# A change to a kernel

A Trainium2 kernel in raw Bass. Each change is traced through the code before it is run; then its result is given, and at the end why.

## The inputs

From the reference program:

~~~python
kernel_name = 'mk_gnn_preln_d2_gnn_r32_c69fe7'
~~~

The reference program's inputs, by name, type and shape:

~~~text
x: float32 [3125, 64]
src: int32 [103125]
dst: int32 [103125]
edge_weight: float32 [103125]
L0_gnn_W: float32 [64, 128]
L0_gnn_bn_gamma: float32 [64]
L0_gnn_bn_beta: float32 [64]
L0_gnn_bn_mean: float32 [64]
L0_gnn_bn_var: float32 [64]
L1_gnn_manifold_weights: float32 [11]
~~~

## The kernel

This version passes the check below. Parts that the changes do not touch are left out, as marked.

~~~python
from contextlib import ExitStack
import concourse.bass as bass
from concourse import mybir
F32 = mybir.dt.float32
F16 = mybir.dt.float16
I32 = mybir.dt.int32
I16 = mybir.dt.int16
ALU = mybir.AluOpType
ACT = mybir.ActivationFunctionType
AX = mybir.AxisListType
N = 3125
C = 64
P = 125
NJ = N // P
E = 103125
T = E // P
G = 11
SLOTS = 3
NG = T // G
BODY = NG // SLOTS
OH = 3
CHUNK = 500
BPC = CHUNK // P
CHUNKS = [(c * CHUNK, min(CHUNK, N - c * CHUNK)) for c in range(-(-N // CHUNK))]
NC = len(CHUNKS)
LAYERS = 10
UJ = 5
NQ = NJ // UJ
RESIDENT = (1, 4)
STREAMED = (NC - 1) * (NQ - len(RESIDENT))
RING = 3
LN_EPS = 1e-5
BN_EPS = 1e-5
NORM_EPS = 1e-8
W_UP = 512.0
RSQRT_MAGIC = float(0x5F3759DF)
A_HI = 2.0 ** -11
H_UP = 4096.0
UNSCALE = 1.0 / (W_UP * A_HI * H_UP)
def gnn_kernel(nc, x_d, src_d, dst_d, ew_d, w_d, gamma_d, beta_d, mean_d, var_d, mix_d, out_d):
    p_d = nc.dram_tensor("p_rows", (N, C), F32, kind="Internal").ap()
    q_d = nc.dram_tensor("q_rows", (N, C), F32, kind="Internal").ap()
    key_d = nc.dram_tensor("key_rows", (T, P), F32, kind="Internal").ap()
    adj_d = nc.dram_tensor("adjacency", (N * N + P, 1), F32, kind="Internal").ap()
    adj_rows = adj_d[0:N * N, :].rearrange("(j p d) o -> p j (d o)", p=P, d=N)
    split_d = nc.dram_tensor("split_units", (STREAMED, P, UJ * 2 * CHUNK), F16, kind="Internal").ap()
    ctx = ExitStack()
    with ctx:
        def sb(name, shape, dt):
            return ctx.enter_context(nc.sbuf_tensor(name, shape, dt))
        def sem(name):
            return ctx.enter_context(nc.semaphore(name))
        ps = [ctx.enter_context(nc.psum_tensor(f"bank{b}", [128, 512], F32)) for b in range(8)]
# ... lines 54 to 56 left out
        hh_all = sb("hh_all", [P, 4, NJ, 2 * C], F16)
        hh = [[hh_all[:, 2 * a + s] for s in range(2)] for a in range(2)]
        stage0 = sb("stage0", [P, UJ * CHUNK], F32)
        UNIT = UJ * 2 * CHUNK
        LAST = NJ * 2 * P
        n_res = (NC - 1) * len(RESIDENT)
        ARENA = (n_res + RING) * UNIT + LAST
        arena = sb("arena", [P, ARENA], F16)
# ... lines 65 to 69 left out
        at = [0]
        def carve(shape, dt):
            n = 1
            for s in shape:
                n *= s
            halves = n if dt in (F16, I16) else 2 * n
            at[0] += at[0] % 2
            v = arena[:, at[0]:at[0] + halves]
            at[0] += halves
            assert at[0] <= ARENA
            v = v if dt == F16 else v.bitcast(dt)
            if len(shape) == 2:
                v = v.rearrange("p (a b) -> p a b", b=shape[1])
            return v
        src_i = carve([T], I32)
        dst_i = carve([T], I32)
        w_up = carve([T], F32)
        src_f = carve([T], F32)
        key_f = carve([T], F32)
        to_spare = carve([T], F32)
        iota16 = carve([N + 1], I16)
        onehot = [carve([N + 1], F16) for _ in range(OH)]
        ident = carve([P], F32)
        before = carve([P], F32)
        iota_sq = carve([P], I32)
        spare_i = carve([1], I32)
        keyrow = [carve([G, P], F32) for _ in range(SLOTS)]
        equal = carve([G, P], F32)
        repeat = [carve([G, P], F32) for _ in range(SLOTS)]
        count = carve([G], F32)
        shift = carve([G], F32)
        src_x = [carve([G], I32) for _ in range(SLOTS)]
        dst_x = [carve([G], I32) for _ in range(SLOTS)]
        adj_x = [carve([G], I32) for _ in range(SLOTS)]
        src_c = [carve([G], F32) for _ in range(SLOTS)]
        w_c = [carve([G], F32) for _ in range(SLOTS)]
        w_sum = [carve([G], F32) for _ in range(SLOTS)]
        gathers_at = at[0]
        p_g = [carve([G, C], F32) for _ in range(SLOTS)]
        q_g = [carve([G, C], F32) for _ in range(SLOTS)]
        norm_s = arena[:, gathers_at:gathers_at + 2 * NJ * C].bitcast(F32).rearrange("p (j c) -> p j c", c=C)
        assert at[0] >= gathers_at + 2 * NJ * C
        messages_at = at[0]
        pre = [carve([G, C], F32) for _ in range(SLOTS)]
        msg = [carve([G, C], F32) for _ in range(SLOTS)]
        h0t = arena[:, messages_at:messages_at + 2 * N].bitcast(F32)
        assert at[0] >= messages_at + 2 * N
        msg16 = [carve([G, 2 * C], F16) for _ in range(SLOTS)]
        key_t = carve([G, P], F32)
        zeros = carve([N], F32)
        zeros16 = carve([128 + CHUNK], F16)
        norm_c = carve([NJ, C], F32)
        pq = hh_all[:, 0:2].rearrange("p a j c -> p (a j c)").bitcast(F32).rearrange("p (j c) -> p j c", c=2 * C)
        w_nat = carve([2 * C], F32)
# ... lines 124 to 129 left out
        stat = [sb(f"stat{k}", [P, NJ], F32) for k in range(4)]
# ... lines 131 to 138 left out
        edges_loaded, x_loaded, bn_loaded, mix_loaded, w_loaded = (
            sem(n) for n in ("edges_loaded", "x_loaded", "bn_loaded", "mix_loaded", "w_loaded"))
        iotas_ready, ident_ready, zeros_ready = sem("iotas_ready"), sem("ident_ready"), sem("zeros_ready")
        zero_filled = sem("zero_filled")
        key_ready, key_turned, key_t_copied, key_stored = (
            sem("key_ready"), sem("key_turned"), sem("key_t_copied"), sem("key_stored"))
        h0_ready, h0_turned, h0t_copied = sem("h0_ready"), sem("h0_turned"), sem("h0t_copied")
        w_turned, w_folded, pq_made, pq_ready, pq_stored = (
            sem("w_turned"), sem("w_folded"), sem("pq_made"), sem("pq_ready"), sem("pq_stored"))
        dve_step = sem("dve_step")
        keyrow_loaded = [sem(f"keyrow_loaded{s}") for s in range(SLOTS)]
        gathered = [sem(f"gathered{s}") for s in range(SLOTS)]
        keyrow_free, tiles_begun, groups_begun, repeat_ready, repeat_summed, prep_ready = (
            sem("keyrow_free"), sem("tiles_begun"), sem("groups_begun"), sem("repeat_ready"), sem("repeat_summed"), sem("prep_ready"))
        scattered = sem("scattered")
        pre_ready, msg_hi_ready, msg_ready = sem("pre_ready"), sem("msg_hi_ready"), sem("msg_ready")
        msg_done = sem("msg_done")
# ... lines 156 to 178 left out
        SPLITS = [(c, q, UJ * q, UJ) for c, q in units] + [(NC - 1, 0, 0, 20), (NC - 1, 1, 20, 5)]
        def split_out(c, q):
            if c == NC - 1:
                return last_adj[:, 20 * q:20 + 5 * q]
            return res[resident_of[c, q]] if (c, q) in resident_of else ring[streamed_of[c, q] % 2]
        @block.sync
        def _(sp):
            for dram, tile in ((src_d, src_i), (dst_d, dst_i), (ew_d, w_up)):
                sp.dma_start(tile, dram.rearrange("(p t) -> p t", t=T)).then_inc(edges_loaded, 16)
            sp.dma_start(z_acc[:], x_d.rearrange("(j p) c -> p j c", p=P)).then_inc(x_loaded, 16)
            sp.dma_start(w_nat[0:C, :], w_d).then_inc(w_loaded, 16)
            for k, dram in enumerate((gamma_d, beta_d, mean_d, var_d)):
                sp.dma_start(bn[:, k, :], dram.partition_broadcast(P)).then_inc(bn_loaded, 16)
            sp.dma_start(mix[:], mix_d.partition_broadcast(P)).then_inc(mix_loaded, 16)
            sp.wait_ge(key_t_copied, 3)
            sp.dma_start(key_d.rearrange("(a q) p -> q a p", q=T // G), key_t[0:T // G]).then_inc(key_stored, 16)
            sp.wait_ge(pq_ready, 1)
            sp.dma_start(p_d.rearrange("(j p) c -> p j c", p=P), pq[:, :, 0:C]).then_inc(pq_stored, 16)
            sp.dma_start(q_d.rearrange("(j p) c -> p j c", p=P), pq[:, :, C:2 * C]).then_inc(pq_stored, 16)
            sp.wait_ge(zeros_ready, 1)
            for j in range(NJ):
                sp.dma_start(adj_rows[:, j, :], zeros).then_inc(zero_filled, 16)
            sp.wait_ge(key_stored, 16)
            key_flat = key_d.rearrange("t p -> (t p)")
            with sp.Fori(0, BODY) as i:
                for s in range(SLOTS):
                    sp.wait_ge(keyrow_free, i * SLOTS + (s + 1))
                    sp.dma_start(keyrow[s].rearrange("p a b -> p (a b)"),
                                 key_flat[bass.ds((i * SLOTS + s) * (G * P), G * P)].partition_broadcast(P)
                                 ).then_inc(keyrow_loaded[s], 16)
            sp.wait_ge(scattered, 16 * T + 16)
            sp.wait_ge(hh_ready, NC)
            for k, (c, q, j0, nj) in enumerate(SPLITS):
                d0, nd = CHUNKS[c]
                if k >= 2:
                    sp.wait_ge(stage_free, k - 1)
                sp.dma_start(stage[k % 2][:, 0:nj * nd].rearrange("p (j d) -> p j d", d=nd),
                             adj_rows[:, j0:j0 + nj, d0:d0 + nd]).then_inc(adj_loaded[k % 2], 16)
# ... lines 217 to 227 left out
        def _(pool):
            nc.gpsimd.iota(iota16, pattern=[[1, N + 1]], base=0, channel_multiplier=0).then_inc(iotas_ready, 1)
            nc.gpsimd.iota(iota_sq, pattern=[[1, P]], base=0, channel_multiplier=-1).then_inc(iotas_ready, 1)
            nc.gpsimd.iota(spare_i, pattern=[[1, 1]], base=N * N, channel_multiplier=1).then_inc(iotas_ready, 1)
            nc.gpsimd.iota(iota_fold, pattern=[[1, C]], base=0, channel_multiplier=-1).then_inc(iotas_ready, 1)
            pool.sem_inc(tiles_begun, 2 * G)
            pool.wait_ge(zeros_ready, 1)
            nc.gpsimd.dma_start(adj_d[N * N:N * N + P, :], zeros[:, 0:1]).then_inc(scattered, 16)
            pool.wait_ge(pq_stored, 32)
            pool.wait_ge(zero_filled, 16 * NJ)
            def group(i, s):
                pool.wait_ge(prep_ready, i * SLOTS + (s + 1))
                pool.sem_inc(groups_begun, 1)
                for k in range(G):
                    t = i * (SLOTS * G) + (s * G + k)
                    nc.gpsimd.indirect_dma_start(
                        out=p_g[s][:, k, :], out_offset=None, in_=p_d,
                        in_offset=bass.IndirectOffsetOnAxis(ap=src_x[s][:, k:k + 1], axis=0)).then_inc(gathered[s], 16)
                    nc.gpsimd.indirect_dma_start(
                        out=q_g[s][:, k, :], out_offset=None, in_=q_d,
                        in_offset=bass.IndirectOffsetOnAxis(ap=dst_x[s][:, k:k + 1], axis=0)).then_inc(gathered[s], 16)
                    pool.wait_ge(scattered, t * 16 + 16)
                    pool.sem_inc(tiles_begun, 1)
                    nc.gpsimd.indirect_dma_start(
                        out=adj_d, out_offset=bass.IndirectOffsetOnAxis(ap=adj_x[s][:, k:k + 1], axis=0),
                        in_=w_sum[s][:, k:k + 1], in_offset=None, compute_op=ALU.add).then_inc(scattered, 16)
            with nc.gpsimd.Fori(0, BODY) as i:
                for s in range(SLOTS):
                    group(i, s)
        @block.scalar
        def _(act):
            def message(i, s):
                act.wait_ge(pre_ready, i * SLOTS + (s + 1))
                nc.scalar.activation(msg[s], pre[s], ACT.Silu).then_inc(msg_done, 1)
                act.wait_ge(msg_done, i * SLOTS + (s + 1))
                nc.scalar.activation(msg16[s][:, :, 0:C], msg[s], ACT.Copy).then_inc(msg_hi_ready, 1)
            with nc.scalar.Fori(0, BODY) as i:
                for s in range(SLOTS):
                    message(i, s)
            act.wait_ge(out0_ready, 1)
            for c, (d0, nd) in enumerate(CHUNKS):
                if c >= 2:
                    act.wait_ge(out0_turned, c - 1)
                nc.scalar.activation(halves_sb[c % 2][:, 0:nd], ps[c][:, 0:nd], ACT.Copy).then_inc(out0_copied, 1)
            act.wait_ge(h1_ready, 1)
# ... lines 273 to 311 left out
        def _(dve):
            done = [0]
            def link(ins):
                done[0] += 1
                ins.then_inc(dve_step, 1)
                dve.wait_ge(dve_step, done[0])
# ... lines 318 to 344 left out
            nc.vector.tensor_scalar(before, iota_sq, 0.0, None, ALU.is_lt)
# ... lines 346 to 348 left out
            dve.sem_inc(ident_ready, 1)
            dve.wait_ge(edges_loaded, 48)
            link(nc.vector.tensor_copy(src_f, src_i))
            link(nc.vector.scalar_tensor_tensor(out=key_f, in0=src_f, scalar=float(N), in1=dst_i,
                                                op0=ALU.mult, op1=ALU.add))
            dve.sem_inc(key_ready, 1)
            link(nc.vector.tensor_scalar(w_up, w_up, W_UP, None, ALU.mult))
            link(nc.vector.tensor_copy(stat[0][:, 0:1], spare_i))
            link(nc.vector.tensor_scalar(to_spare, key_f, -1.0, stat[0][:, 0:1], ALU.mult, ALU.add))
            for k in range(3):
                na = min(4, G - 4 * k)
                dve.wait_ge(key_turned, k + 1)
                nc.vector.tensor_copy(key_t[0:T // G, 4 * k:4 * k + na, :],
                                      ps[k][0:T // G, 0:na * P].rearrange("q (a p) -> q a p", p=P)
                                      ).then_inc(key_t_copied, 1)
# ... lines 364 to 385 left out
            dve.sem_inc(pq_ready, 1)
            PREP, USE = 9, 1
            base0 = done[0]
            def prep(g, slot_turn, s, step0):
                step = [0]
                def did(ins):
                    step[0] += 1
                    ins.then_inc(dve_step, 1)
                    dve.wait_ge(dve_step, step0 + step[0])
                cols = bass.ds(g * G, G)
                dve.wait_ge(tiles_begun, g * G + 1)
                did(nc.vector.tensor_copy(w_c[s], w_up[:, cols]))
                dve.wait_ge(keyrow_loaded[s], slot_turn * 16 + 16)
                did(nc.vector.tensor_tensor(equal, keyrow[s], key_f[:, cols].unsqueeze(2).to_broadcast([P, G, P]),
                                            ALU.is_equal))
                dve.sem_inc(keyrow_free, 1)
                did(nc.vector.tensor_tensor(repeat[s], equal, before.unsqueeze(1).to_broadcast([P, G, P]), ALU.mult))
                dve.sem_inc(repeat_ready, 1)
                did(nc.vector.tensor_reduce(out=count, in_=repeat[s], axis=AX.X, op=ALU.add))
                did(nc.vector.scalar_tensor_tensor(out=shift, in0=count, scalar=1.0, in1=to_spare[:, cols],
                                                   op0=ALU.min, op1=ALU.mult))
                nc.vector.tensor_copy(src_x[s], src_i[:, cols])
                nc.vector.tensor_copy(dst_x[s], dst_i[:, cols])
                did(nc.vector.tensor_copy(src_c[s], src_f[:, cols]))
                did(nc.vector.tensor_tensor(adj_x[s], shift, key_f[:, cols], ALU.add))
                dve.wait_ge(repeat_summed, g + 1)
                did(nc.vector.tensor_tensor(w_sum[s], w_c[s], ps[7][0:P, 0:G], ALU.add))
                dve.sem_inc(prep_ready, 1)
                assert step[0] == PREP - 1
            def use(g, slot_turn, s, step0):
                dve.wait_ge(gathered[s], slot_turn * (32 * G) + 32 * G)
                nc.vector.tensor_tensor(pre[s], p_g[s], q_g[s], ALU.add).then_inc(pre_ready, 1)
                for k in range(G):
                    t = g * G + k
                    if k == OH:
                        dve.wait_ge(msg_hi_ready, g + 1)
                        nc.vector.tensor_tensor(msg16[s][:, :, C:2 * C], msg[s], msg16[s][:, :, 0:C],
                                                ALU.subtract).then_inc(msg_ready, 1)
                    dve.wait_ge(onehot_free, t + 1)
                    nc.vector.tensor_scalar(onehot[(s * G + k) % OH], iota16, src_c[s][:, k:k + 1], None,
                                            ALU.is_equal).then_inc(onehot_ready, 1)
            S = PREP - 1
            prep(0, 0, 0, base0)
# ... lines 429 to 466 left out
            STEPS = 17
# ... lines 468 to 477 left out
                        def did(ins):
                            step[0] += 1
                            ins.then_inc(dve_step, 1)
                            dve.wait_ge(dve_step, i * (2 * NC * STEPS) + (base1 + kk * STEPS + step[0]))
# ... lines 482 to 512 left out
        def _(pe):
            pe.wait_ge(ident_ready, 1)
            pe.wait_ge(key_ready, 1)
            for k in range(3):
                for a in range(4 * k, min(4 * k + 4, G)):
                    last = nc.tensor.transpose(ps[k][0:T // G, (a % 4) * P:(a % 4 + 1) * P],
                                               key_f[:, a * (T // G):(a + 1) * (T // G)], ident)
                last.then_inc(key_turned, 1)
            pe.wait_ge(w_loaded, 16)
            for h in range(2):
                last = nc.tensor.transpose(ps[3][0:C, h * C:(h + 1) * C], w_nat[0:C, h * C:(h + 1) * C],
# ... lines 524 to 547 left out
            def sum_repeats(g, s):
                pe.wait_ge(repeat_ready, g + 1)
                for k in range(G):
                    last = nc.tensor.matmul(ps[7][0:P, k:k + 1], repeat[s][:, k, :], w_c[s][:, k:k + 1],
                                            start=True, stop=True)
                last.then_inc(repeat_summed, 1)
            def add_messages(g, s):
                pe.wait_ge(msg_ready, g + 1)
                for k in range(G):
                    pe.wait_ge(onehot_ready, g * G + (k + 1))
                    for c, (d0, nd) in enumerate(CHUNKS):
                        last = nc.tensor.matmul(ps[c][:, 0:nd], msg16[s][:, k, :],
                                                onehot[(s * G + k) % OH][:, d0:d0 + nd], start=False, stop=False)
                    last.then_inc(onehot_free, 1)
            sum_repeats(0, 0)
            with nc.tensor.Fori(0, BODY - 1) as i:
                for s in range(SLOTS):
                    sum_repeats(i * SLOTS + (s + 1), (s + 1) % SLOTS)
                    add_messages(i * SLOTS + s, s)
            for s in range(SLOTS):
                g = (BODY - 1) * SLOTS + s
                if g + 1 < NG:
                    sum_repeats(g + 1, (s + 1) % SLOTS)
                add_messages(g, s)
            for c, (d0, nd) in enumerate(CHUNKS):
                last = nc.tensor.matmul(ps[c][:, 0:nd], zeros16[:, 0:128], zeros16[:, 128:128 + nd],
                                        start=False, stop=True)
            last.then_inc(out0_ready, 1)
            for c, (d0, nd) in enumerate(CHUNKS):
                pe.wait_ge(out0_copied, c + 1)
# ... lines 578 to 583 left out
            def turn(c, k, b):
                pe.wait_ge(bank_free, k + (NC + 1))
                for u in range(CHUNKS[c][1] // P):
                    last = nc.tensor.matmul(ps[TURN[c]][0:P, u * C:(u + 1) * C], halves_sb[b][:, u * P:(u + 1) * P],
                                            fold[:], start=True, stop=True)
                last.then_inc(turned, 1)
            with nc.tensor.Fori(0, LAYERS // 2) as i:
                for half in range(2):
                    for c, (d0, nd) in enumerate(CHUNKS):
# ... lines 593 to 595 left out
                        for j in range(NJ):
# ... lines 597 to 615 left out
                            if j == 12 and c > 0:
                                turn(c - 1, k - 1, (kk - 1) % 2)
                        last.then_inc(product_ready, 1)
                    turn(NC - 1, k, kk % 2)
ACC = [0, 1, 2, 0, 1, 2, 3]
TURN = [4, 5, 6, 4, 5, 6, 7]
_INS = ['x', 'src', 'dst', 'edge_weight', 'L0_gnn_W', 'L0_gnn_bn_gamma', 'L0_gnn_bn_beta', 'L0_gnn_bn_mean',
        'L0_gnn_bn_var', 'L1_gnn_manifold_weights']
def kernel(**inputs):
# ... lines 625 to 630 left out
    for name in _INS:
        a = _np.ascontiguousarray(inputs[name])
        arrays[f"in_{name}_dram"] = a
        args.append(nc.dram_tensor(f"in_{name}_dram", a.shape, _mybir.dt.from_np(a.dtype), kind="ExternalInput").ap())
    args.append(nc.dram_tensor("out_0_dram", (N, C), _mybir.dt.float32, kind="ExternalOutput").ap())
# ... lines 636 to 639 left out
~~~

## The check

Each version is built for the chip and then run in the instruction-level simulator with its race detector on. The run must end, and the outputs must be finite and agree with the reference within bounds. A version can fail by a data race, a semaphore race, a deadlock, NaN or inf, wrong values, a read of memory that it has not written, or a refusal by the build. The simulator fills memory that was never written with NaN and refuses most reads of bytes that still belong to an earlier tile.

## Change 1, to the kernel above

~~~diff
--- before.py
+++ after.py
@@ -19,6 +19,12 @@
 NG = T // G
 BODY = NG // SLOTS
 OH = 3
+BUNDLES = [tuple(range(k, min(k + 2, G))) for k in range(0, G, 2)]
+NB = len(BUNDLES)
+PIECES = [(0, 6), (6, G)]
+WINDOW = P
+TROWS = T // G
+Q_UP = 256.0
 CHUNK = 500
 BPC = CHUNK // P
 CHUNKS = [(c * CHUNK, min(CHUNK, N - c * CHUNK)) for c in range(-(-N // CHUNK))]
@@ -39,9 +45,10 @@
 UNSCALE = 1.0 / (W_UP * A_HI * H_UP)
 def gnn_kernel(nc, x_d, src_d, dst_d, ew_d, w_d, gamma_d, beta_d, mean_d, var_d, mix_d, out_d):
     p_d = nc.dram_tensor("p_rows", (N, C), F32, kind="Internal").ap()
-    q_d = nc.dram_tensor("q_rows", (N, C), F32, kind="Internal").ap()
+    q_d = nc.dram_tensor("q_rows", (N + 1, C), F32, kind="Internal").ap()
+    q16_d = nc.dram_tensor("q_halves", (N, 2 * C), F16, kind="Internal").ap()
     key_d = nc.dram_tensor("key_rows", (T, P), F32, kind="Internal").ap()
-    adj_d = nc.dram_tensor("adjacency", (N * N + P, 1), F32, kind="Internal").ap()
+    adj_d = nc.dram_tensor("adjacency", (N * N + 2 * P, 1), F32, kind="Internal").ap()
     adj_rows = adj_d[0:N * N, :].rearrange("(j p d) o -> p j (d o)", p=P, d=N)
     split_d = nc.dram_tensor("split_units", (STREAMED, P, UJ * 2 * CHUNK), F16, kind="Internal").ap()
     ctx = ExitStack()
@@ -81,45 +88,61 @@
             if len(shape) == 2:
                 v = v.rearrange("p (a b) -> p a b", b=shape[1])
             return v
-        src_i = carve([T], I32)
-        dst_i = carve([T], I32)
+        src_f = carve([T], F32)
+        dst_f = carve([T], F32)
         w_up = carve([T], F32)
-        src_f = carve([T], F32)
         key_f = carve([T], F32)
         to_spare = carve([T], F32)
+        in_window = carve([T], F32)
+        cols = carve([T], F32)
+        q_index = carve([T], I32)
+        w16 = carve([T, 2], F16)
+        window_node = carve([NG], F32)
+        first_node = carve([NG], F32)
+        first_i = carve([NG], I32)
+        outside = carve([NG], I32)
         iota16 = carve([N + 1], I16)
         onehot = [carve([N + 1], F16) for _ in range(OH)]
         ident = carve([P], F32)
-        before = carve([P], F32)
+        ones = carve([P], F32)
+        before = carve([2, P], F16)
         iota_sq = carve([P], I32)
         spare_i = carve([1], I32)
+        spare_f = carve([1], F32)
+        row_f = carve([1], F32)
+        rows_at = at[0]
         keyrow = [carve([G, P], F32) for _ in range(SLOTS)]
-        equal = carve([G, P], F32)
-        repeat = [carve([G, P], F32) for _ in range(SLOTS)]
+        dstrow = [carve([G, P], I32) for _ in range(SLOTS)]
+        rows = [arena[:, rows_at + k * 2 * G * P:rows_at + (k + 1) * 2 * G * P].bitcast(F32)
+                .rearrange("p (a b) -> p a b", b=P) for k in range(6)]
+        src_row_i, dst_row_i, w_row, src_row, dst_row, key_row = rows
+        src_row_i, dst_row_i = src_row_i.bitcast(I32), dst_row_i.bitcast(I32)
+        pick_dst = [carve([G, P], F16) for _ in range(SLOTS)]
+        REP = sum((2 * len(b) - 1) * P for b in BUNDLES)
+        repeat = [carve([REP], F16) for _ in range(SLOTS)]
         count = carve([G], F32)
         shift = carve([G], F32)
         src_x = [carve([G], I32) for _ in range(SLOTS)]
-        dst_x = [carve([G], I32) for _ in range(SLOTS)]
+        q_x = carve([G], I32)
         adj_x = [carve([G], I32) for _ in range(SLOTS)]
         src_c = [carve([G], F32) for _ in range(SLOTS)]
-        w_c = [carve([G], F32) for _ in range(SLOTS)]
+        key_c = carve([G], F32)
+        node_c = carve([1], F32)
+        w16_c = [carve([G, 2], F16) for _ in range(SLOTS)]
         w_sum = [carve([G], F32) for _ in range(SLOTS)]
+        q_window = [carve([2 * C], F16) for _ in range(SLOTS)]
         gathers_at = at[0]
         p_g = [carve([G, C], F32) for _ in range(SLOTS)]
-        q_g = [carve([G, C], F32) for _ in range(SLOTS)]
+        msg = [carve([G, C], F32) for _ in range(SLOTS)]
         norm_s = arena[:, gathers_at:gathers_at + 2 * NJ * C].bitcast(F32).rearrange("p (j c) -> p j c", c=C)
-        assert at[0] >= gathers_at + 2 * NJ * C
-        messages_at = at[0]
-        pre = [carve([G, C], F32) for _ in range(SLOTS)]
-        msg = [carve([G, C], F32) for _ in range(SLOTS)]
-        h0t = arena[:, messages_at:messages_at + 2 * N].bitcast(F32)
-        assert at[0] >= messages_at + 2 * N
+        h0t = arena[:, gathers_at:gathers_at + 2 * N].bitcast(F32)
+        assert at[0] >= gathers_at + 2 * N
         msg16 = [carve([G, 2 * C], F16) for _ in range(SLOTS)]
-        key_t = carve([G, P], F32)
         zeros = carve([N], F32)
         zeros16 = carve([128 + CHUNK], F16)
         norm_c = carve([NJ, C], F32)
         pq = hh_all[:, 0:2].rearrange("p a j c -> p (a j c)").bitcast(F32).rearrange("p (j c) -> p j c", c=2 * C)
+        q16 = hh_all[:, 2]
         w_nat = carve([2 * C], F32)
         w_t = carve([2 * C], F32)
         w_fold = carve([2 * C], F32)
@@ -140,16 +163,20 @@
             sem(n) for n in ("edges_loaded", "x_loaded", "bn_loaded", "mix_loaded", "w_loaded"))
         iotas_ready, ident_ready, zeros_ready = sem("iotas_ready"), sem("ident_ready"), sem("zeros_ready")
         zero_filled = sem("zero_filled")
-        key_ready, key_turned, key_t_copied, key_stored = (
-            sem("key_ready"), sem("key_turned"), sem("key_t_copied"), sem("key_stored"))
+        key_ready, rows_turned, columns_copied, columns_ready, key_stored = (
+            sem(n) for n in ("key_ready", "rows_turned", "columns_copied", "columns_ready", "key_stored"))
+        firsts_ready, firsts_spread, inside_ready, inside_summed, windows_ready = (
+            sem(n) for n in ("firsts_ready", "firsts_spread", "inside_ready", "inside_summed", "windows_ready"))
+        window_made, window_out = sem("window_made"), sem("window_out")
+        q_ready, q_step, q_landed = sem("q_ready"), sem("q_step"), sem("q_landed")
         h0_ready, h0_turned, h0t_copied = sem("h0_ready"), sem("h0_turned"), sem("h0t_copied")
         w_turned, w_folded, pq_made, pq_ready, pq_stored = (
             sem("w_turned"), sem("w_folded"), sem("pq_made"), sem("pq_ready"), sem("pq_stored"))
         dve_step = sem("dve_step")
         keyrow_loaded = [sem(f"keyrow_loaded{s}") for s in range(SLOTS)]
         gathered = [sem(f"gathered{s}") for s in range(SLOTS)]
-        keyrow_free, tiles_begun, groups_begun, repeat_ready, repeat_summed, prep_ready = (
-            sem("keyrow_free"), sem("tiles_begun"), sem("groups_begun"), sem("repeat_ready"), sem("repeat_summed"), sem("prep_ready"))
+        keyrow_free, bundles_begun, groups_begun, repeat_ready, repeat_summed, prep_ready = (
+            sem("keyrow_free"), sem("bundles_begun"), sem("groups_begun"), sem("repeat_ready"), sem("repeat_summed"), sem("prep_ready"))
         scattered = sem("scattered")
         pre_ready, msg_hi_ready, msg_ready = sem("pre_ready"), sem("msg_hi_ready"), sem("msg_ready")
         msg_done = sem("msg_done")
@@ -183,29 +210,40 @@
             return res[resident_of[c, q]] if (c, q) in resident_of else ring[streamed_of[c, q] % 2]
         @block.sync
         def _(sp):
-            for dram, tile in ((src_d, src_i), (dst_d, dst_i), (ew_d, w_up)):
-                sp.dma_start(tile, dram.rearrange("(p t) -> p t", t=T)).then_inc(edges_loaded, 16)
             sp.dma_start(z_acc[:], x_d.rearrange("(j p) c -> p j c", p=P)).then_inc(x_loaded, 16)
+            for dram, tile in ((src_d, src_row_i), (dst_d, dst_row_i), (ew_d, w_row)):
+                sp.dma_start(tile[0:TROWS], dram.rearrange("(a q p) -> q a p", q=TROWS, p=P)
+                             ).then_inc(edges_loaded, 16)
             sp.dma_start(w_nat[0:C, :], w_d).then_inc(w_loaded, 16)
             for k, dram in enumerate((gamma_d, beta_d, mean_d, var_d)):
                 sp.dma_start(bn[:, k, :], dram.partition_broadcast(P)).then_inc(bn_loaded, 16)
             sp.dma_start(mix[:], mix_d.partition_broadcast(P)).then_inc(mix_loaded, 16)
-            sp.wait_ge(key_t_copied, 3)
-            sp.dma_start(key_d.rearrange("(a q) p -> q a p", q=T // G), key_t[0:T // G]).then_inc(key_stored, 16)
+            sp.wait_ge(key_ready, 1)
+            sp.dma_start(key_d.rearrange("(a q) p -> q a p", q=TROWS), key_row[0:TROWS]).then_inc(key_stored, 16)
             sp.wait_ge(pq_ready, 1)
             sp.dma_start(p_d.rearrange("(j p) c -> p j c", p=P), pq[:, :, 0:C]).then_inc(pq_stored, 16)
-            sp.dma_start(q_d.rearrange("(j p) c -> p j c", p=P), pq[:, :, C:2 * C]).then_inc(pq_stored, 16)
+            sp.dma_start(q_d[0:N, :].rearrange("(j p) c -> p j c", p=P), pq[:, :, C:2 * C]).then_inc(pq_stored, 16)
             sp.wait_ge(zeros_ready, 1)
-            for j in range(NJ):
-                sp.dma_start(adj_rows[:, j, :], zeros).then_inc(zero_filled, 16)
+            sp.dma_start(q_d[N:N + 1, :], zeros[0:1, 0:C]).then_inc(pq_stored, 16)
+            sp.dma_start(q16_d.rearrange("(j p) c -> p j c", p=P), q16).then_inc(pq_stored, 16)
+            sp.wait_ge(pq_stored, 64)
             sp.wait_ge(key_stored, 16)
+            sp.wait_ge(columns_ready, 1)
+            sp.wait_ge(windows_ready, 1)
             key_flat = key_d.rearrange("t p -> (t p)")
             with sp.Fori(0, BODY) as i:
                 for s in range(SLOTS):
-                    sp.wait_ge(keyrow_free, i * SLOTS + (s + 1))
+                    g = i * SLOTS + s
+                    node = sp.value_load(first_i[0:1, bass.ds(g, 1)], min_val=0, max_val=N - WINDOW)
+                    sp.wait_ge(keyrow_free, g + 1)
                     sp.dma_start(keyrow[s].rearrange("p a b -> p (a b)"),
-                                 key_flat[bass.ds((i * SLOTS + s) * (G * P), G * P)].partition_broadcast(P)
+                                 key_flat[bass.ds(g * (G * P), G * P)].partition_broadcast(P)
                                  ).then_inc(keyrow_loaded[s], 16)
+                    sp.dma_start(dstrow[s].rearrange("p a b -> p (a b)"),
+                                 dst_d[bass.ds(g * (G * P), G * P)].partition_broadcast(P)
+                                 ).then_inc(keyrow_loaded[s], 16)
+                    sp.wait_ge(window_out, g * 2 + 2)
+                    sp.dma_start(q_window[s], q16_d[bass.ds(node, WINDOW), :]).then_inc(keyrow_loaded[s], 16)
             sp.wait_ge(scattered, 16 * T + 16)
             sp.wait_ge(hh_ready, NC)
             for k, (c, q, j0, nj) in enumerate(SPLITS):
@@ -230,40 +268,78 @@
             nc.gpsimd.iota(iota_sq, pattern=[[1, P]], base=0, channel_multiplier=-1).then_inc(iotas_ready, 1)
             nc.gpsimd.iota(spare_i, pattern=[[1, 1]], base=N * N, channel_multiplier=1).then_inc(iotas_ready, 1)
             nc.gpsimd.iota(iota_fold, pattern=[[1, C]], base=0, channel_multiplier=-1).then_inc(iotas_ready, 1)
-            pool.sem_inc(tiles_begun, 2 * G)
+            pool.sem_inc(bundles_begun, 2 * NB)
             pool.wait_ge(zeros_ready, 1)
-            nc.gpsimd.dma_start(adj_d[N * N:N * N + P, :], zeros[:, 0:1]).then_inc(scattered, 16)
-            pool.wait_ge(pq_stored, 32)
+            nc.gpsimd.dma_start(adj_d[N * N:N * N + 2 * P, :].rearrange("(p a) o -> p (a o)", a=2), zeros[:, 0:2]
+                                ).then_inc(scattered, 16)
+            pool.wait_ge(pq_stored, 64)
+            pool.wait_ge(windows_ready, 1)
             pool.wait_ge(zero_filled, 16 * NJ)
             def group(i, s):
                 pool.wait_ge(prep_ready, i * SLOTS + (s + 1))
                 pool.sem_inc(groups_begun, 1)
-                for k in range(G):
-                    t = i * (SLOTS * G) + (s * G + k)
-                    nc.gpsimd.indirect_dma_start(
-                        out=p_g[s][:, k, :], out_offset=None, in_=p_d,
-                        in_offset=bass.IndirectOffsetOnAxis(ap=src_x[s][:, k:k + 1], axis=0)).then_inc(gathered[s], 16)
-                    nc.gpsimd.indirect_dma_start(
-                        out=q_g[s][:, k, :], out_offset=None, in_=q_d,
-                        in_offset=bass.IndirectOffsetOnAxis(ap=dst_x[s][:, k:k + 1], axis=0)).then_inc(gathered[s], 16)
-                    pool.wait_ge(scattered, t * 16 + 16)
-                    pool.sem_inc(tiles_begun, 1)
-                    nc.gpsimd.indirect_dma_start(
-                        out=adj_d, out_offset=bass.IndirectOffsetOnAxis(ap=adj_x[s][:, k:k + 1], axis=0),
-                        in_=w_sum[s][:, k:k + 1], in_offset=None, compute_op=ALU.add).then_inc(scattered, 16)
+                for bundle in BUNDLES:
+                    for k in bundle:
+                        nc.gpsimd.indirect_dma_start(
+                            out=p_g[s][:, k, :], out_offset=None, in_=p_d,
+                            in_offset=bass.IndirectOffsetOnAxis(ap=src_x[s][:, k:k + 1], axis=0)
+                        ).then_inc(gathered[s], 16)
+                    pool.wait_ge(scattered, i * (SLOTS * G * 16) + (s * G + bundle[0]) * 16 + 16)
+                    pool.sem_inc(bundles_begun, 1)
+                    for k in bundle:
+                        nc.gpsimd.indirect_dma_start(
+                            out=adj_d, out_offset=bass.IndirectOffsetOnAxis(ap=adj_x[s][:, k:k + 1], axis=0),
+                            in_=w_sum[s][:, k:k + 1], in_offset=None, compute_op=ALU.add).then_inc(scattered, 16)
+                g = i * SLOTS + s
+                some_outside = pool.value_load(outside[0:1, bass.ds(g, 1)], min_val=0, max_val=G * P)
+                with pool.If(some_outside > 0):
+                    nc.gpsimd.tensor_copy(q_x, q_index[:, bass.ds(g * G, G)]).then_inc(q_step, 1)
+                    pool.wait_ge(q_step, 1)
+                    pool.sem_clear(q_step)
+                    pool.wait_ge(gathered[s], i * (16 * G) + 16 * G)
+                    pool.sem_inc(groups_begun, 1)
+                    for k in range(G):
+                        nc.gpsimd.indirect_dma_start(
+                            out=p_g[s][:, k, :], out_offset=None, in_=q_d,
+                            in_offset=bass.IndirectOffsetOnAxis(ap=q_x[:, k:k + 1], axis=0),
+                            compute_op=ALU.add).then_inc(q_landed, 16)
+                    pool.wait_ge(q_landed, 16 * G)
+                    pool.sem_clear(q_landed)
+                pool.sem_inc(q_ready, 1)
             with nc.gpsimd.Fori(0, BODY) as i:
                 for s in range(SLOTS):
                     group(i, s)
         @block.scalar
         def _(act):
-            def message(i, s):
-                act.wait_ge(pre_ready, i * SLOTS + (s + 1))
-                nc.scalar.activation(msg[s], pre[s], ACT.Silu).then_inc(msg_done, 1)
-                act.wait_ge(msg_done, i * SLOTS + (s + 1))
+            act.sem_inc(window_out, 2 * SLOTS)
+            act.wait_ge(zeros_ready, 1)
+            for j in range(NJ):
+                nc.scalar.dma_start(adj_rows[:, j, :], zeros).then_inc(zero_filled, 16)
+            def window_rows(g, s, piece):
+                k0, k1 = PIECES[piece]
+                act.wait_ge(window_made, g * 2 + (piece + 1))
+                nc.scalar.activation(msg[s][:, k0:k1, :],
+                                     ps[7][0:P, 0:(k1 - k0) * C].rearrange("p (k c) -> p k c", c=C),
+                                     ACT.Copy, scale=1.0 / Q_UP).then_inc(window_out, 1)
+            def message(g, s):
+                act.wait_ge(pre_ready, g + 1)
+                nc.scalar.activation(msg[s], msg[s], ACT.Silu).then_inc(msg_done, 1)
+                act.wait_ge(msg_done, g + 1)
                 nc.scalar.activation(msg16[s][:, :, 0:C], msg[s], ACT.Copy).then_inc(msg_hi_ready, 1)
-            with nc.scalar.Fori(0, BODY) as i:
+            window_rows(0, 0, 0)
+            window_rows(0, 0, 1)
+            with nc.scalar.Fori(0, BODY - 1) as i:
                 for s in range(SLOTS):
-                    message(i, s)
+                    window_rows(i * SLOTS + (s + 1), (s + 1) % SLOTS, 0)
+                    message(i * SLOTS + s, s)
+                    window_rows(i * SLOTS + (s + 1), (s + 1) % SLOTS, 1)
+            for s in range(SLOTS):
+                g = (BODY - 1) * SLOTS + s
+                if g + 1 < NG:
+                    window_rows(g + 1, (s + 1) % SLOTS, 0)
+                message(g, s)
+                if g + 1 < NG:
+                    window_rows(g + 1, (s + 1) % SLOTS, 1)
             act.wait_ge(out0_ready, 1)
             for c, (d0, nd) in enumerate(CHUNKS):
                 if c >= 2:
@@ -342,25 +418,57 @@
             layernorm_relu(z_acc[:], norm_c, norm_s).then_inc(h0_ready, 1)
             dve.wait_ge(iotas_ready, 4)
             link(nc.vector.tensor_scalar(ident, iota_sq, 0.0, None, ALU.is_equal))
-            nc.vector.tensor_scalar(before, iota_sq, 0.0, None, ALU.is_lt)
+            nc.vector.memset(ones, 1.0)
+            nc.vector.memset(before[:, 0, :], 1.0)
+            nc.vector.tensor_scalar(before[:, 1, :], iota_sq, 0.0, None, ALU.is_lt)
+            link(nc.vector.tensor_copy(spare_f, spare_i))
+            nc.vector.tensor_scalar(row_f, spare_f, -float(N * N), None, ALU.add)
             nc.vector.tensor_scalar(fold_b, iota_fold, -float(C), None, ALU.is_equal)
             link(nc.vector.tensor_scalar(fold[:], iota_fold, 0.0, None, ALU.is_equal))
             link(nc.vector.tensor_tensor(fold[:], fold[:], fold_b, ALU.add))
             dve.sem_inc(ident_ready, 1)
             dve.wait_ge(edges_loaded, 48)
-            link(nc.vector.tensor_copy(src_f, src_i))
-            link(nc.vector.scalar_tensor_tensor(out=key_f, in0=src_f, scalar=float(N), in1=dst_i,
+            nc.vector.tensor_copy(dst_row[0:TROWS], dst_row_i[0:TROWS])
+            link(nc.vector.tensor_copy(src_row[0:TROWS], src_row_i[0:TROWS]))
+            link(nc.vector.scalar_tensor_tensor(
+                out=key_row[0:TROWS].rearrange("q a p -> q (a p)"),
+                in0=src_row[0:TROWS].rearrange("q a p -> q (a p)"), scalar=float(N),
+                in1=dst_row[0:TROWS].rearrange("q a p -> q (a p)"), op0=ALU.mult, op1=ALU.add))
+            dve.sem_inc(key_ready, 1)
+            for n, column in enumerate((src_f, dst_f, w_up)):
+                for half, (a0, a1) in enumerate(((0, 6), (6, G))):
+                    dve.wait_ge(rows_turned, 2 * n + half + 1)
+                    nc.vector.tensor_copy(column[:, a0 * TROWS:a1 * TROWS],
+                                          ps[2 * (n % 2) + half][0:P, 0:(a1 - a0) * TROWS]
+                                          ).then_inc(columns_copied, 1)
+            dve.wait_ge(columns_copied, 6)
+            link(nc.vector.scalar_tensor_tensor(out=key_f, in0=src_f, scalar=float(N), in1=dst_f,
                                                 op0=ALU.mult, op1=ALU.add))
-            dve.sem_inc(key_ready, 1)
+            dve.sem_inc(columns_ready, 1)
             link(nc.vector.tensor_scalar(w_up, w_up, W_UP, None, ALU.mult))
-            link(nc.vector.tensor_copy(stat[0][:, 0:1], spare_i))
-            link(nc.vector.tensor_scalar(to_spare, key_f, -1.0, stat[0][:, 0:1], ALU.mult, ALU.add))
-            for k in range(3):
-                na = min(4, G - 4 * k)
-                dve.wait_ge(key_turned, k + 1)
-                nc.vector.tensor_copy(key_t[0:T // G, 4 * k:4 * k + na, :],
-                                      ps[k][0:T // G, 0:na * P].rearrange("q (a p) -> q a p", p=P)
-                                      ).then_inc(key_t_copied, 1)
+            link(nc.vector.tensor_copy(w16[:, :, 0], w_up))
+            link(nc.vector.tensor_tensor(w16[:, :, 1], w_up, w16[:, :, 0], ALU.subtract))
+            link(nc.vector.tensor_scalar(to_spare, key_f, -1.0, spare_f, ALU.mult, ALU.add))
+            second = to_spare.rearrange("p (g k) -> p g k", k=G)[:, :, 1:G:2]
+            link(nc.vector.tensor_scalar(second, second, float(P), None, ALU.add))
+            dve.wait_ge(firsts_spread, 1)
+            link(nc.vector.tensor_scalar(first_node, ps[4][0:P, 0:NG], float(N - WINDOW), None, ALU.min))
+            nc.vector.tensor_copy(first_i, first_node)
+            nc.vector.tensor_scalar(window_node, first_node, row_f, None, ALU.add)
+            grouped = (lambda v: v.rearrange("p (g k) -> p g k", k=G))
+            link(nc.vector.tensor_tensor(grouped(cols), grouped(dst_f),
+                                         first_node.unsqueeze(2).to_broadcast([P, NG, G]), ALU.subtract))
+            link(nc.vector.tensor_scalar(in_window, cols, 0.0, None, ALU.is_ge))
+            link(nc.vector.scalar_tensor_tensor(out=in_window, in0=cols, scalar=float(WINDOW), in1=in_window,
+                                                op0=ALU.is_lt, op1=ALU.mult))
+            link(nc.vector.tensor_scalar(cols, dst_f, -1.0, float(N), ALU.mult, ALU.add))
+            link(nc.vector.tensor_tensor(cols, cols, in_window, ALU.mult))
+            link(nc.vector.tensor_tensor(q_index, cols, dst_f, ALU.add))
+            link(nc.vector.tensor_reduce(out=first_node, in_=grouped(in_window), axis=AX.X, op=ALU.add))
+            dve.sem_inc(inside_ready, 1)
+            dve.wait_ge(inside_summed, 1)
+            link(nc.vector.tensor_scalar(outside, ps[5][0:P, 0:NG], -1.0, float(G * P), ALU.mult, ALU.add))
+            dve.sem_inc(windows_ready, 1)
             dve.wait_ge(bn_loaded, 64)
             link(nc.vector.tensor_scalar(bias, bn[:, 3, :], BN_EPS, None, ALU.add))
             rsqrt(link, inv, bn[:, 3, :], bias)
@@ -383,8 +491,11 @@
                                         bias.unsqueeze(1).to_broadcast([P, nj, C]), ALU.add)
                 link(nc.vector.tensor_copy(pq[:, d0 // P:d0 // P + nj, C:2 * C], got[:, :, C:2 * C]))
                 dve.sem_inc(pq_copied, 1)
+            link(nc.vector.tensor_scalar(q16[:, :, 0:C], pq[:, :, C:2 * C], Q_UP, None, ALU.mult))
+            link(nc.vector.scalar_tensor_tensor(out=q16[:, :, C:2 * C], in0=pq[:, :, C:2 * C], scalar=Q_UP,
+                                                in1=q16[:, :, 0:C], op0=ALU.mult, op1=ALU.subtract))
             dve.sem_inc(pq_ready, 1)
-            PREP, USE = 9, 1
+            STEPS0 = 6
             base0 = done[0]
             def prep(g, slot_turn, s, step0):
                 step = [0]
@@ -392,29 +503,42 @@
                     step[0] += 1
                     ins.then_inc(dve_step, 1)
                     dve.wait_ge(dve_step, step0 + step[0])
-                cols = bass.ds(g * G, G)
-                dve.wait_ge(tiles_begun, g * G + 1)
-                did(nc.vector.tensor_copy(w_c[s], w_up[:, cols]))
-                dve.wait_ge(keyrow_loaded[s], slot_turn * 16 + 16)
-                did(nc.vector.tensor_tensor(equal, keyrow[s], key_f[:, cols].unsqueeze(2).to_broadcast([P, G, P]),
-                                            ALU.is_equal))
+                own = bass.ds(g * G, G)
+                dve.wait_ge(bundles_begun, g * NB + 1)
+                nc.vector.tensor_copy(w16_c[s], w16[:, own, :])
+                nc.vector.tensor_copy(src_x[s], src_f[:, own])
+                nc.vector.tensor_copy(src_c[s], src_f[:, own])
+                nc.vector.tensor_copy(node_c, window_node[:, bass.ds(g, 1)])
+                did(nc.vector.tensor_copy(key_c, key_f[:, own]))
+                dve.wait_ge(keyrow_loaded[s], slot_turn * 48 + 48)
+                at = 0
+                for bundle in BUNDLES:
+                    for n, k in enumerate(bundle):
+                        w = (n + 1) * P
+                        nc.vector.scalar_tensor_tensor(
+                            out=repeat[s][:, at:at + w],
+                            in0=keyrow[s][:, bundle[0]:k + 1, :].rearrange("p a b -> p (a b)"),
+                            scalar=key_c[:, k:k + 1],
+                            in1=before[:, 1 - n:2, :].rearrange("p a b -> p (a b)"),
+                            op0=ALU.is_equal, op1=ALU.mult, accum_out=count[:, k:k + 1])
+                        at += w
+                did(nc.vector.tensor_scalar(pick_dst[s], dstrow[s], node_c, None, ALU.is_equal))
                 dve.sem_inc(keyrow_free, 1)
-                did(nc.vector.tensor_tensor(repeat[s], equal, before.unsqueeze(1).to_broadcast([P, G, P]), ALU.mult))
                 dve.sem_inc(repeat_ready, 1)
-                did(nc.vector.tensor_reduce(out=count, in_=repeat[s], axis=AX.X, op=ALU.add))
-                did(nc.vector.scalar_tensor_tensor(out=shift, in0=count, scalar=1.0, in1=to_spare[:, cols],
+                did(nc.vector.scalar_tensor_tensor(out=shift, in0=count, scalar=1.0, in1=to_spare[:, own],
                                                    op0=ALU.min, op1=ALU.mult))
-                nc.vector.tensor_copy(src_x[s], src_i[:, cols])
-                nc.vector.tensor_copy(dst_x[s], dst_i[:, cols])
-                did(nc.vector.tensor_copy(src_c[s], src_f[:, cols]))
-                did(nc.vector.tensor_tensor(adj_x[s], shift, key_f[:, cols], ALU.add))
+                did(nc.vector.tensor_tensor(adj_x[s], shift, key_f[:, own], ALU.add))
                 dve.wait_ge(repeat_summed, g + 1)
-                did(nc.vector.tensor_tensor(w_sum[s], w_c[s], ps[7][0:P, 0:G], ALU.add))
+                later = ps[7][0:P, REP_AT:REP_AT + 2 * G].rearrange("p (k h) -> p k h", h=2)
+                did(nc.vector.tensor_reduce(out=shift, in_=later, axis=AX.X, op=ALU.add))
+                did(nc.vector.tensor_tensor(w_sum[s], w_up[:, own], shift, ALU.add))
                 dve.sem_inc(prep_ready, 1)
-                assert step[0] == PREP - 1
+                assert step[0] == STEPS0
             def use(g, slot_turn, s, step0):
-                dve.wait_ge(gathered[s], slot_turn * (32 * G) + 32 * G)
-                nc.vector.tensor_tensor(pre[s], p_g[s], q_g[s], ALU.add).then_inc(pre_ready, 1)
+                dve.wait_ge(gathered[s], slot_turn * (16 * G) + 16 * G)
+                dve.wait_ge(q_ready, g + 1)
+                dve.wait_ge(window_out, g * 2 + (2 + 2 * SLOTS))
+                nc.vector.tensor_tensor(msg[s], p_g[s], msg[s], ALU.add).then_inc(pre_ready, 1)
                 for k in range(G):
                     t = g * G + k
                     if k == OH:
@@ -424,7 +548,7 @@
                     dve.wait_ge(onehot_free, t + 1)
                     nc.vector.tensor_scalar(onehot[(s * G + k) % OH], iota16, src_c[s][:, k:k + 1], None,
                                             ALU.is_equal).then_inc(onehot_ready, 1)
-            S = PREP - 1
+            S = STEPS0
             prep(0, 0, 0, base0)
             with nc.vector.Fori(0, BODY - 1) as i:
                 for s in range(SLOTS):
@@ -513,11 +637,20 @@
         def _(pe):
             pe.wait_ge(ident_ready, 1)
             pe.wait_ge(key_ready, 1)
-            for k in range(3):
-                for a in range(4 * k, min(4 * k + 4, G)):
-                    last = nc.tensor.transpose(ps[k][0:T // G, (a % 4) * P:(a % 4 + 1) * P],
-                                               key_f[:, a * (T // G):(a + 1) * (T // G)], ident)
-                last.then_inc(key_turned, 1)
+            for n, row in enumerate((src_row, dst_row, w_row)):
+                for half, (a0, a1) in enumerate(((0, 6), (6, G))):
+                    if n == 2:
+                        pe.wait_ge(columns_copied, half + 1)
+                    for a in range(a0, a1):
+                        last = nc.tensor.transpose(ps[2 * (n % 2) + half][0:P, (a - a0) * TROWS:(a - a0 + 1) * TROWS],
+                                                   row[0:TROWS, a, :], ident[0:TROWS, 0:TROWS])
+                    last.then_inc(rows_turned, 1)
+            pe.wait_ge(columns_ready, 1)
+            nc.tensor.matmul(ps[4][0:P, 0:NG], ones[0:1, :], dst_f[0:1, 0:T:G], start=True,
+                             stop=True).then_inc(firsts_spread, 1)
+            pe.wait_ge(inside_ready, 1)
+            nc.tensor.matmul(ps[5][0:P, 0:NG], ones, first_node, start=True, stop=True).then_inc(inside_summed, 1)
+            pe.wait_ge(windows_ready, 1)
             pe.wait_ge(w_loaded, 16)
             for h in range(2):
                 last = nc.tensor.transpose(ps[3][0:C, h * C:(h + 1) * C], w_nat[0:C, h * C:(h + 1) * C],
@@ -547,28 +680,57 @@
             pe.sem_inc(onehot_free, OH)
             def sum_repeats(g, s):
                 pe.wait_ge(repeat_ready, g + 1)
-                for k in range(G):
-                    last = nc.tensor.matmul(ps[7][0:P, k:k + 1], repeat[s][:, k, :], w_c[s][:, k:k + 1],
-                                            start=True, stop=True)
+                at = 0
+                for bundle in BUNDLES:
+                    starts = []
+                    for n in range(len(bundle)):
+                        starts.append(at)
+                        at += (n + 1) * P
+                    for m, k in enumerate(bundle):
+                        for n in range(m, len(bundle)):
+                            last = nc.tensor.matmul(
+                                ps[7][0:P, REP_AT + 2 * k:REP_AT + 2 * k + 2],
+                                repeat[s][:, starts[n] + m * P:starts[n] + (m + 1) * P],
+                                w16_c[s][:, bundle[n], :], start=(n == m), stop=(n == len(bundle) - 1))
                 last.then_inc(repeat_summed, 1)
-            def add_messages(g, s):
+            def window_rows(g, s, piece):
+                k0, k1 = PIECES[piece]
+                for k in range(k0, k1):
+                    for h in range(2):
+                        last = nc.tensor.matmul(ps[7][0:P, (k - k0) * C:(k - k0 + 1) * C], pick_dst[s][:, k, :],
+                                                q_window[s][:, h * C:(h + 1) * C], start=(h == 0), stop=(h == 1))
+                last.then_inc(window_made, 1)
+            def second_piece(g, s):
+                pe.wait_ge(window_out, g * 2 + (1 + 2 * SLOTS))
+                pe.wait_ge(prep_ready, g + 1)
+                window_rows(g, s, 1)
+            def add_messages(g, s, tiles):
                 pe.wait_ge(msg_ready, g + 1)
-                for k in range(G):
+                for k in tiles:
                     pe.wait_ge(onehot_ready, g * G + (k + 1))
                     for c, (d0, nd) in enumerate(CHUNKS):
                         last = nc.tensor.matmul(ps[c][:, 0:nd], msg16[s][:, k, :],
                                                 onehot[(s * G + k) % OH][:, d0:d0 + nd], start=False, stop=False)
                     last.then_inc(onehot_free, 1)
+            def group(g, s, last_group):
+                n = (s + 1) % SLOTS
+                if not last_group:
+                    pe.wait_ge(window_out, g * 2 + (2 + 2 * SLOTS))
+                    sum_repeats(g + 1, n)
+                    window_rows(g + 1, n, 0)
+                add_messages(g, s, range(0, 6))
+                if not last_group:
+                    second_piece(g + 1, n)
+                add_messages(g, s, range(6, G))
             sum_repeats(0, 0)
+            window_rows(0, 0, 0)
+            second_piece(0, 0)
             with nc.tensor.Fori(0, BODY - 1) as i:
                 for s in range(SLOTS):
-                    sum_repeats(i * SLOTS + (s + 1), (s + 1) % SLOTS)
-                    add_messages(i * SLOTS + s, s)
+                    group(i * SLOTS + s, s, False)
             for s in range(SLOTS):
                 g = (BODY - 1) * SLOTS + s
-                if g + 1 < NG:
-                    sum_repeats(g + 1, (s + 1) % SLOTS)
-                add_messages(g, s)
+                group(g, s, g + 1 == NG)
             for c, (d0, nd) in enumerate(CHUNKS):
                 last = nc.tensor.matmul(ps[c][:, 0:nd], zeros16[:, 0:128], zeros16[:, 128:128 + nd],
                                         start=False, stop=True)
@@ -617,6 +779,7 @@
                                 turn(c - 1, k - 1, (kk - 1) % 2)
                         last.then_inc(product_ready, 1)
                     turn(NC - 1, k, kk % 2)
+REP_AT = 400
 ACC = [0, 1, 2, 0, 1, 2, 3]
 TURN = [4, 5, 6, 4, 5, 6, 7]
 _INS = ['x', 'src', 'dst', 'edge_weight', 'L0_gnn_W', 'L0_gnn_bn_gamma', 'L0_gnn_bn_beta', 'L0_gnn_bn_mean',
~~~

### Trace

1. Hunks in order.
- Constants: `BUNDLES` (five pairs and one single, `NB` = 6), `PIECES`, `WINDOW` = 125, `TROWS` = 75, `Q_UP`.
- DRAM: `q_d` gains a row, `q16_d` is new, `adj_d` has 2P spare rows.
- Arena: new index, window, `dstrow`, `pick_dst` and `q_window` tiles; `rows` overlays `keyrow`/`dstrow`; `norm_s` and `h0t` both start at `gathers_at`; `pre`, `q_g` and `key_t` go.
- Semaphores: `window_made`, `window_out`, `q_ready`, `q_step`, `q_landed`, `bundles_begun`, `columns_*` and others.
- SP: row loads, key store, per-group window loads.
- Pool: scatters in bundles, conditional q accumulate.
- ACT: zero fill, `window_rows`, `message` in place on `msg`.
- DVE: columns, windows, `q16`, new `prep` with `STEPS0 = 6`, new `use`.
- PE: row transposes in banks 0–3, matmuls in banks 4 and 5, window rows and repeat sums sharing bank 7, `REP_AT = 400`.

2. Does the arena fit? The tiles through `outside` take 15450 halves, `onehot` ends at 27954, and the small tiles end at 28960. `keyrow` and `dstrow` end at 45460, `pick_dst` with padding at 49588, and `repeat` (3 × 2000) at 55588. `q_window` ends at 56392, `p_g` and `msg` at 64840, `msg16` at 69064, `zeros` at 75314, `zeros16` at 75942, `norm_c` at 79142, and the three `w_` tiles at 79910. `ARENA` is 15 × 5000 + 6250 = 81250. That leaves 1340 halves (2680 bytes) for the tiles carved in the lines left out; `carve` asserts the bound, and the unseen sizes are not guessed.

3. Overlays. `rows` spans 6 × 2750 = 16500 halves, exactly `keyrow` plus `dstrow`. SP overwrites them only after `sp.wait_ge(key_stored, 16)` and `columns_ready`; the latter follows all six column copies, hence all transposes. `norm_s` is finished at `h0_ready`, and `h0t` is built from the turned result. Pool reaches `p_g` after `pq_stored` 64, and ACT reaches `msg[0]` after `window_made`, which PE increments after its h0t matmuls.

4. Edge layout. The load `(a q p) -> q a p` and the transposes put edge t·125 + p, with t = a·75 + q, at `[p, t]`. `key_d` rows and the `dst_d` slice at g·1375 use the same order. In bank use, n = 2 returns to banks 0 and 1 only after `columns_copied` reaches 1 and 2.

5. Bundle arithmetic. For pair (0,1), `repeat` holds P then 2P columns; the n = 1 part compares tile 0 under all ones and tile 1 under the triangle. PE adds n = 0 and n = 1 into tile 0's two columns, then n = 1 into tile 1's. Can the two scatters of a pair, now in flight together, hit one address? A later duplicate moves to N²+p, or N²+P+p for odd k through `second`, so the real indices differ. The next bundle waits for the full earlier count, for example 16·2 + 16 = 48 for bundle 1 of group 0. The indices are disjoint.

6. Slot reuse. `bundles_begun` starts at 12. `prep(3)` waits for 19, so group 1's first bundle has passed `scattered` ≥ 192: the zero DMA plus all eleven group 0 scatters. `adj_x[0]` and `w_sum[0]` are free. `q_window[0]` for g = 3 waits for `window_out` 8 = 6 + group 0's two pieces. `gathered[s]` grows by 176 a turn, as both its waits expect.

7. Conditional path. Could `q_step` race? `q_step` is incremented, waited in full and cleared inside Pool's own sequence. `wait_ge(gathered[s], ...)` precedes the accumulates into `p_g`, and `q_ready` follows `q_landed` 176; DVE waits on `q_ready`. Index N reads the zero row stored under `pq_stored`. `groups_begun` has no printed waiter, so its variable count meets no printed wait.

8. DVE steps. `did` is called for `key_c`, `pick_dst`, `shift`, `adj_x`, the reduce and `w_sum`: six, matching `STEPS0`. `first_node` is rewritten by a linked reduce after its earlier readers.

9. Deadlock run. For g = 0, PE does sums 1 and piece 0 of group 1, then waits for `msg_ready` 1. DVE finishes `prep(1)`, then `use(0)` needs `window_out` 8, which prologue pieces 0 and 1 supply. ACT takes piece 0 of 1, message 0, then piece 1 of 1; PE makes piece 1 after tiles 0–5. The `use` loop itself is left out in part. A middle trip shifts every count uniformly; the last group skips the next-group work on PE and ACT alike. No cycle appears.

10. Bank 7 by bytes. Piece 0 uses columns 0–383, piece 1 columns 0–319, sums 400–421. Do the window matmuls' `start` flags spoil the sums? The Trainium skill's PSUM page says `first_mm` clears bits over the bank, not data, and the sums are complete by then. The values survive.

11. Bank 7 by engine. In `group`, PE runs `sum_repeats(g + 1, n)`, whose last matmul does `last.then_inc(repeat_summed, 1)`, and at once `window_rows(g + 1, n, 0)`: twelve matmuls into `ps[7][0:P, 0:384]`. DVE in `prep(g + 1)` leaves `dve.wait_ge(repeat_summed, g + 1)` on that same increment and reads `ps[7][0:P, REP_AT:REP_AT + 2 * G]`. What orders the read against the twelve writes? `pe.wait_ge(prep_ready, g + 1)` stands only in `second_piece`, after piece 0. `window_out` at the head of `group` concerns the preceding group's pieces. For the prologue: `repeat_summed` = 1 releases DVE while PE writes columns 0–383 with no wait. The same occurs on each later trip.

12. Do different columns excuse it? The PSUM page states that a TensorE write and a VectorE read of one bank and quadrant collide even at disjoint columns, and that reads against reads do too. Both cover partitions 0–124, all four quadrants. ACT's piece 0 read, released by `window_made`, is also unordered with the DVE reduce. The `prep_ready` wait closes only piece 1.

13. Weighing. Values, counts and slots trace cleanly. The standing fault is bank 7: PE's first-piece writes, and ACT's read of them, have no order with the DVE reduce of the repeat sums, from group 0 on. It is a conflict by bank rather than by byte, so if the detector compares bytes only, the version would pass. The forecast is a data race reported as a PSUM bank conflict, with moderate confidence.

Verdict before the run: it fails with a data race (chance of passing: 42 in 100).

### Result

The version failed with a data race.

~~~text
PsumBankConflict: PSUM bank conflict (core 0): DVE READ(bank7) and the earlier PE WRITE(bank7) both use PSUM bank 7, partitions 0-31, and nothing orders them: the earlier instruction is PE instruction #122 and engine DVE is only synchronized with PE instructions through #110.
Prior Instruction I-3658 :  PE Matmult out=[dt.float32@bank7_set+320:[[512, 125], [1, 64]]] in=[dt.float16@arena_set+56072:[[81250, 125], [1, 64]], dt.float16@arena_set+46085:[[81250, 125], [1, 125]]] start_tensor_calc=False stop_tensor_calc=True tile_size=(128, 128) tile_position=(0, 0)  update:S[window_made]++1
Current Instruction I-1573 : DVE TensorReduce wait:S[repeat_summed]>=1 out=[dt.float32@arena_set+27805:[[40625, 125], [1, 11]]] in=[dt.float32@bank7_set+400:[[512, 125], [2, 11], [1, 2]]] op=AluOpType.add axis=AxisListType.X  update:S[dve_step]++1
~~~

## Trying a fix

Step 11 found this. PE instruction #122 writes `bank7` columns 320–383, tile 5 of piece 0; DVE's TensorReduce at column 400 is synchronized only through #110, the last repeat sum. All twelve first-piece matmuls need the `prep_ready` wait, so it belongs in `window_rows`.

~~~diff
--- before.py
+++ after.py
@@ -696,4 +696,5 @@
             def window_rows(g, s, piece):
                 k0, k1 = PIECES[piece]
+                pe.wait_ge(prep_ready, g + 1)
                 for k in range(k0, k1):
                     for h in range(2):
@@ -703,5 +704,4 @@
             def second_piece(g, s):
                 pe.wait_ge(window_out, g * 2 + (1 + 2 * SLOTS))
-                pe.wait_ge(prep_ready, g + 1)
                 window_rows(g, s, 1)
             def add_messages(g, s, tiles):
~~~

Both pieces now follow the linked DVE reduce, and ACT's read follows through `window_made`. The new risk is a cycle: `prep(g + 1)` needs only repeat sums already issued, older scatters and window pieces up to group g - 2, so none appears if the left-out loop likely puts that prep before `use(g)`, as the old second-piece wait already demanded. Paired scatters in flight and values not yet reached remain the larger doubt. Chance of passing: 80 in 100.

The patched version passed the check.

The pass confirms the added order and that it brings no deadlock; the patched version was not run on a chip. The patch cures the fault: both pieces now wait for `prep_ready`. It orders slightly more than the bank needs, because that count also follows the `w_sum` add, and gives up the overlap of piece 0 with the end of `prep`. The forecast's order of `prep(g + 1)` before `use(g)` rested on left-out lines. No other printed place needs the same mend.

## Why change 1 failed

The deciding rule is in the Trainium skill's PSUM page: two engines that access one bank and quadrant at the same time collide whichever columns they touch, so a wait has to order accesses by bank and quadrant.

In the first kernel the same wait on `repeat_summed` was safe. Only `sum_repeats` wrote bank 7 in that loop, and its next call waited for a `repeat_ready` that DVE raises after the read.

On a chip (not run) an overlap would raise `PSUM_COLLISION` and mostly return wrong data to the read; PE starts its matmuls as DVE is released, so harm is likely.

The trace in hindsight. Steps 11 and 12 decided it, and both hold. The arena sums agree with the printed offsets: `shift` at 27805 words, tile 5 of `pick_dst` at 46085 halves, the second half of `q_window` at 56072.

The result settles step 13's doubt whether the detector compares bytes only: it reports by bank. Step 12's second pair, ACT's read against DVE's, is not in the message. The patched version orders it too, because `window_made` now follows PE's wait for `prep_ready`, which DVE raises after its read. Steps 2, 3 and 9 rested partly on left-out lines.

To carry over. When a change places a second use in a PSUM bank, look for an order between any two engines' accesses to it, reads against reads included, by bank and quadrant rather than by columns. An increment that a read waits on does not order that read before the matmuls issued after the increment.
